# A change to a kernel

A Trainium2 kernel in raw Bass. Each change is traced through the code before it is run; then its result is given, and at the end why.

## The inputs

From the reference program:

~~~python
kernel_name = 'mk_xattn_ffn_d4_seqx_r8_9ecff3'
~~~

The reference program's inputs, by name, type and shape:

~~~text
x: float32 [16, 64, 128]
ctx_1024: float32 [16, 64, 128]
fside_1x16xSxS2_0: float32 [1, 16, 64, 64]
mask_BxS2_if0: int32 [16, 64]
mask_Bx1xSxS2_ik1: int32 [16, 1, 64, 64]
L0_xattn_Wq: float32 [128, 128]
L0_xattn_bq: float32 [128]
L0_xattn_Wk: float32 [128, 128]
L0_xattn_bk: float32 [128]
L0_xattn_Wv: float32 [128, 128]
L0_xattn_bv: float32 [128]
L0_xattn_Wo: float32 [128, 128]
L0_xattn_bo: float32 [128]
L0_ffn_gate_w: float32 [128, 8]
L0_ffn_gate_b: float32 [8]
L0_ffn_rw1: float32 [8, 128, 256]
L0_ffn_rb1: float32 [8, 256]
L0_ffn_rw2: float32 [8, 128, 256]
L0_ffn_rb2: float32 [8, 256]
L0_ffn_rw3: float32 [8, 256, 128]
L0_ffn_rb3: float32 [8, 128]
L0_ffn_sw1: float32 [2, 128, 256]
L0_ffn_sb1: float32 [2, 256]
L0_ffn_sw2: float32 [2, 128, 256]
L0_ffn_sb2: float32 [2, 256]
L0_ffn_sw3: float32 [2, 256, 128]
L0_ffn_sb3: float32 [2, 128]
L1_xattn_wqg: float32 [128]
L1_xattn_bqg: float32 [128]
L1_xattn_wkg: float32 [128]
L1_xattn_bkg: float32 [128]
L1_xattn_wvg: float32 [128]
L1_xattn_bvg: float32 [128]
L1_xattn_wql: float32 [128]
L1_xattn_bql: float32 [128]
L1_xattn_wkl: float32 [128]
L1_xattn_bkl: float32 [128]
L1_xattn_wvl: float32 [128]
L1_xattn_bvl: float32 [128]
L1_xattn_wp: float32 [128]
L1_xattn_bp: float32 [128]
L1_ffn_weight_q: int8 [128, 128]
L1_ffn_weight_scale: float32 [128]
L1_ffn_bias: float32 [128]
L2_xattn_Wk: float32 [128, 128]
L2_xattn_bk: float32 [128]
L2_xattn_Wv: float32 [128, 128]
L2_xattn_bv: float32 [128]
L2_xattn_Wq: float32 [128, 128]
L2_xattn_bq: float32 [128]
L2_xattn_Woff: float32 [80, 128]
L2_xattn_boff: float32 [80]
L2_xattn_Wo: float32 [128, 128]
L2_xattn_bo: float32 [128]
L2_ffn_scores: float32 [512, 8]
L2_ffn_expert_weights: float32 [512, 2]
L2_ffn_expert_indices: int32 [512, 2]
L2_ffn_w1: float32 [8, 128, 512]
L2_ffn_w2: float32 [8, 512, 128]
L2_ffn_bias: float32 [128]
L3_xattn_W_q: float32 [128, 128]
L3_xattn_b_q: float32 [128]
L3_xattn_W_k: float32 [128, 128]
L3_xattn_b_k: float32 [128]
L3_xattn_W_v: float32 [128, 128]
L3_xattn_b_v: float32 [128]
L3_xattn_W_o: float32 [128, 128]
L3_xattn_b_o: float32 [128]
L3_ffn_w_gate: float32 [384, 128]
L3_ffn_w_up: float32 [384, 128]
L3_ffn_w_down: float32 [128, 384]
~~~

## The kernel

This version passes the check below. Parts that the changes do not touch are left out, as marked.

~~~python
from contextlib import ExitStack
import numpy as np
import concourse.bass as bass
from concourse import mybir
P = 128
B, S, D = 16, 64, 128
T = B * S
NT = T // P
H, HD = 16, 8
NK = 5
NE, NSH, TOPK, FH = 8, 2, 2, 256
T2 = 512
# ... lines 13 to 17 left out
I32 = mybir.dt.int32
# ... lines 19 to 21 left out
ROWS = ["L0_xattn_bv", "L0_xattn_bo", "L1_xattn_wqg", "L1_xattn_wql", "L1_xattn_bqg", "L1_xattn_bql",
# ... lines 23 to 28 left out
MATS = ["L0_xattn_Wq", "L0_xattn_Wk", "L0_xattn_Wv", "L0_xattn_Wo",
        "L2_xattn_Wk", "L2_xattn_Wv", "L2_xattn_Wq", "L2_xattn_Wo",
        "L3_xattn_W_q", "L3_xattn_W_k", "L3_xattn_W_v", "L3_xattn_W_o"]
NQ = NE + NSH
C_ID = 0
# ... lines 34 to 54 left out
def row_picks():
    c = np.zeros((P, 26, P), np.float32)
    for b in range(2):
        for r in range(20):
            for part in range(3):
                c[S * b + 20 * part + r, r, S * b:S * b + S] = 1.0
                for g in range(2):
                    c[S * b + 20 * g + r, 20 + 3 * g + part, S * b + 20 * part + r] = 1.0
# ... lines 63 to 68 left out
def build(nc, A, out):
    ctx = ExitStack()
    with ctx:
        def sb(name, shape, dt=F32):
            return ctx.enter_context(nc.sbuf_tensor(name, shape, dt))
        def sem(name):
            return ctx.enter_context(nc.semaphore(name))
        V, G, PE, AC = nc.vector, nc.gpsimd, nc.tensor, nc.scalar
        const = sb("const", [P, C_END])
        rows = sb("rows", [P, len(ROWS), D])
        cols = sb("cols", [P, NC_EXP + 4 * NQ + 2])
        mats = sb("mats", [P, len(MATS), D])
        woff = sb("woff", [P, 2, S])
        x_tm = sb("x_tm", [P, NT, D])
        h_tm = sb("h_tm", [P, NT, D])
        h_fm = sb("h_fm", [P, T])
        ctx_fm = sb("ctx_fm", [P, T])
        ctx_tm = sb("ctx_tm", [P, NT, D])
        stats = sb("stats", [P, NT, 6])
        mv = sb("mv", [P, NT, 2])
        rstd = sb("rstd", [P, NT])
        kexp = sb("kexp", [P, B * 4 * S])
        v4 = sb("v4", [P, B * 8 * 32])
        arena = sb("arena", [P, 10240])
        weights = sb("weights", [P, 8192])
        ps = ctx.enter_context(nc.psum_tensor("ps", [P, 8, 512], F32))
        def row(name):
            return rows[:, ROWS.index(name), :]
# ... lines 97 to 99 left out
        def mat(name):
            return mats[:, MATS.index(name), :]
        ident = const[:, C_ID:C_ID + P]
        dve_chain, pool_chain = sem("dve_chain"), sem("pool_chain")
        chained = {"dve": 0, "pool": 0}
        def dve_link(ins):
            chained["dve"] += 1
            ins.then_inc(dve_chain, 1)
            V.wait_ge(dve_chain, chained["dve"])
        def dve_mark(ins):
            chained["dve"] += 1
            ins.then_inc(dve_chain, 1)
            return chained["dve"]
        def pool_link(ins):
# ... lines 114 to 122 stand in the diff
        b3 = sb("b3", [NQ, D])
        gate_w = sb("gate_w", [P, NE])
        gate_b = sb("gate_b", [P, NE])
        w1 = weights[:, 0:NQ * FH].rearrange("p (e h) -> p e h", e=NQ)
        w2 = weights[:, NQ * FH:2 * NQ * FH].rearrange("p (e h) -> p e h", e=NQ)
        w3 = weights[:, 2 * NQ * FH:3 * NQ * FH].rearrange("p (e k d) -> p e k d", e=NQ, k=2)
        block = ctx.enter_context(nc.Block())
        first_mats = 4
        mats0_in = sem("mats0_in")
        @block.sync
        def _(sp):
            x_rows = A["x"].rearrange("(j p) d -> p j d", p=P)
            for k in range(2):
                sp.dma_start(x_tm[:, 4 * k:4 * k + 4], x_rows[:, 4 * k:4 * k + 4]).then_inc(x_in[k], 16)
            sp.dma_start(const[:], A["const"]).then_inc(const_in, 16)
            sp.dma_start(cols[:], A["cols"]).then_inc(cols_in, 16)
            sp.dma_start(rows[:, 0:2], A["rows"][0:2].partition_broadcast(P)).then_inc(rows0_in, 16)
            sp.wait_ge(ctxf_in, 16)
            sp.wait_ge(const_in, 16)
            sp.dma_start(w1, A["moe0_w1"]).then_inc(moe0_in, 16)
            sp.dma_start(w2, A["moe0_w2"]).then_inc(moe0_in, 16)
            sp.dma_start(w3, A["moe0_w3"]).then_inc(moe0_in, 16)
# ... lines 145 to 154 stand in the diff
            act.dma_start(ctx_fm[:], A["ctx_fm"]).then_inc(ctxf_in, 16)
        cleared = sem("cleared")
        V4_CLEAR, KV_CLEAR, AB_CLEAR, V4_CLEAR_AGAIN = 1, 2, 3, 4
        table, table_set = sb("table", [P, 2]), sem("table_set")
        @block.gpsimd
        def _(pool):
            G.memset(table[:], 1.0).then_inc(table_set, 1)
            G.memset(v4[:], 0.0).then_inc(cleared, 1)
        n_sub, n_fm = [0], [0]
        stat_ready, std_ready, tr_ready = sem("var"), sem("std"), sem("hT")
        shift_ready, h_first, h_rest = sem("shift"), sem("h_first"), sem("h_rest")
        shift = sb("shift", [P, NT])
        ON_DVE = 5
        def tile_stats(j):
            return V.bn_stats(stats[:, j, :], x_tm[:, j, :])
        def layernorm(feature_major=True, between=None):
# ... lines 171 to 174 left out
            def _(dve):
                if n == 0:
                    for j in range(NT):
                        if j % 4 == 0:
                            dve.wait_ge(x_in[j // 4], 16)
# ... lines 180 to 189 left out
                for j in range(ON_DVE):
                    ins = V.tensor_scalar(h_tm[:, j, :], x_tm[:, j, :], mv[:, j, 0:1], rstd[:, j:j + 1],
# ... lines 192 to 196 left out
            def _(act):
# ... lines 198 to 203 left out
                for j in range(ON_DVE, NT):
                    ins = AC.activation(h_tm[:, j, :], x_tm[:, j, :], ACT.Identity, bias=shift[:, j:j + 1],
# ... lines 206 to 214 left out
            if feature_major:
                @block.tensor
                def _(pe):
                    if n == 0:
                        pe.wait_ge(const_in, 16)
                    for k in range(2):
                        if k == 0:
                            pe.wait_ge(h_first, n + 1)
                        else:
                            pe.wait_ge(h_rest, 2 * n + 2)
                        for j in range(4):
                            ins = PE.transpose(ps[:, 4 + k, 128 * j:128 * j + 128], h_tm[:, 4 * k + j, :], ident)
                        ins.then_inc(tr_ready, 1)
                n_fm[0] += 1
        def all_stats(tiles=range(NT)):
            for j in tiles:
                ins = tile_stats(j)
            dve_link(ins)
# ... lines 233 to 235 left out
        def wait_h_fm(eng, half=1):
            eng.wait_ge(hf_ready, 2 * n_fm[0] - 1 + half)
        k_fm = sb("k_fm", [P, T])
        q_fm = sb("q_fm", [P, T])
        o_fm = sb("o_fm", [P, T])
# ... lines 241 to 243 left out
        l2buf = sb("l2buf", [P, 8192])
        bqs = sb("bqs", [P, 2])
        bias = arena[:, 8192:9216]
        masks = arena[:, 9216:9728].bitcast(I32).rearrange("p (j k) -> p j k", j=NT)
        seen = arena[:, 9728:10240].rearrange("p (j k) -> p j k", j=NT)
        seen_scale = arena[:, 7168:7680].rearrange("p (j k) -> p j k", j=NT)
        seen_bias = l2buf[:].rearrange("p (j h k) -> p j h k", j=NT, h=H)
        def keys_values(n, layer, wk, wv, bq, bk, bv, masked, work, banks, ready, keys=None):
            s = lambda name: sem(f"{layer}_{name}")
# ... lines 253 to 257 left out
            def guard(t, width, scratch):
                tmp, tmp2, nonf = scratch[:, 0:1024], scratch[:, 1024:2048], scratch[:, 2048:3072].bitcast(I32)
# ... lines 260 to 268 left out
            def expand_keys(dve):
                dve.wait_ge(k_sb, 2)
                for k in range(2):
                    src = over(k_fm[:, 512 * k:512 * k + 512].rearrange("p (b k) -> p b k", b=8), 2, 4)
                    hm = over(over(const[:, C_HM:C_HM + 4], 2, S), 1, 8)
# ... lines 274 to 280 stand in the diff
            def guard_values(dve, half):
                dve.wait_ge(v_sb, 4)
                guard(vdup[:, 2 * half:2 * half + 2].rearrange("p i b e -> p (i b e)"), 1024, work[:, 2048:5120])
                if half == 1:
                    V.sem_inc(v_sb, 1)
            def guard_keys(dve):
                dve.wait_ge(k_sb, 2)
                guard(k_fm[:], T, work[:, 2048:5120])
# ... lines 289 to 301 left out
            def _(pe):
                ready(pe)
                if layer == "L0":
# ... lines 305 to 311 stand in the diff
                if not keys:
                    pe.wait_ge(k_sb, 2)
                for g in range(4):
                    if g >= nb:
                        pe.wait_ge(v_sb, g - nb + 1)
                    for b in range(4):
                        for h2 in range(2):
                            ins = PE.matmul(ps[64 * h2:64 * h2 + 64, banks[g % nb], 128 * b:128 * b + 128],
                                            ctx_fm[:, (4 * g + b) * S:(4 * g + b + 1) * S], mat(wv),
# ... lines 321 to 323 left out
            def _(act):
                ready(act)
                act.wait_ge(cols_in, 16)
                for k in range(0 if keys else 2):
                    act.wait_ge(k_ps, k + 1)
                    AC.activation(k_fm[:, 512 * k:512 * k + 512], ps[:, 6 + k, :], ACT.Identity,
                                  bias=col(bk)).then_inc(k_sb, 1)
            @block.vector
            def _(dve):
                ready(dve)
                dve.wait_ge(const_in, 16)
                dve.wait_ge(cols_in, 16)
                V.tensor_scalar(bqs[:, int(masked):int(masked) + 1], col(bq), 1.0 if masked else SCALE, None,
                                ALU.mult).then_inc(bq_ok, 1)
            return (kx_ready, vx_ready, bq_ok, guard), (evacuate, guard_keys, expand_keys, guard_values, spread_values, v_sb)
        def attention(n, layer, wq, wo, bo, prepared, masked, bm_ready=None):
# ... lines 340 to 343 left out
            s = lambda name: sem(f"{layer}_{name}")
# ... lines 345 to 354 left out
            o_ready, rb_ready = s("o_ps"), s("sums")
            of_ready, y_ready, y_added = s("o_fm"), s("y"), s("y_added")
            if masked:
                @block.tensor
                def _(pe):
                    pe.wait_ge(x_done, n)
                    for k in range(2):
                        wait_h_fm(pe, k)
                        PE.matmul(ps[:, 6 + k, :], mat(wq), h_fm[:, 512 * k:512 * k + 512],
                                  start=True, stop=True).then_inc(q_ps, 1)
                @block.scalar
                def _(act):
                    act.wait_ge(bq_ok, 1)
                    for k in range(2):
                        act.wait_ge(q_ps, k + 1)
                        AC.activation(q_fm[:, 512 * k:512 * k + 512], ps[:, 6 + k, :], ACT.Identity,
                                      bias=bqs[:, 1:2]).then_inc(q_sb, 1)
                @block.vector
                def _(dve):
                    for k in range(2):
                        dve.wait_ge(q_sb, k + 1)
                        guard(q_fm[:, 512 * k:512 * k + 512], 512, arena[:, 0:3072])
                        V.sem_inc(q_ok, 1)
            else:
                @block.gpsimd
                def _(pool):
                    wait_h_tm(pool)
                    pool.wait_ge(rows0_in, 16)
                    pool.wait_ge(v_sb, 4)
                    G.tensor_tensor(x_tm[:], x_tm[:], over(row(bo), 1, NT), ALU.add).then_inc(bo_added, 1)
            @block.tensor
            def _(pe):
# ... lines 387 to 406 left out
                def transposes(j):
# ... lines 408 to 410 left out
                    for k in range(2):
                        if j >= 1:
                            pe.wait_ge(pt_ready, 2 * (j - 1) + k + 1)
                        for c in range(4):
                            ins = PE.transpose(ps[:, 4 + k, 128 * c:128 * c + 128],
                                               prob[j % 3][:, (4 * k + c) * 128:(4 * k + c + 1) * 128], ident)
# ... lines 417 to 434 left out
                for t in range(NT + 3):
# ... lines 436 to 443 left out
                    if 0 <= t - 3 < NT:
                        j = t - 3
                        pe.wait_ge(of_ready, j + 1)
                        if j >= 1:
                            pe.wait_ge(y_added, j)
# ... lines 449 to 451 left out
            def _(act):
                for t in range(NT + 2):
                    if t < NT:
                        act.wait_ge(sub_ready, t + 1)
                        AC.activation(prob[t % 3], prob[t % 3], ACT.Exp).then_inc(exp_ready, 1)
                    if 0 <= t - 1 < NT:
                        j = t - 1
                        if j >= 2:
                            act.wait_ge(o_ready, j - 1)
                        for k in range(2):
                            act.wait_ge(ptT_ready, 2 * j + k + 1)
                            AC.activation(pT[j % 2][:, 512 * k:512 * k + 512], ps[:, 4 + k, :], ACT.Copy)\
                                .then_inc(pt_ready, 1)
            if masked:
# ... lines 466 to 472 stand in the diff
                        pr3 = prob[j % 3].rearrange("p (h k) -> p h k", h=H)
                        G.tensor_tensor(pr3, pr3, over(mx[:, j % 2], 2, S), ALU.subtract).then_inc(sub_ready, 1)
            @block.vector
            def _(dve):
                if masked:
                    dve.wait_ge(bm_ready, NT)
                for t in range(NT + 5):
                    if t < NT:
# ... lines 481 to 496 left out
                        else:
# ... lines 498 to 503 left out
                            for g in range(2):
                                dve.wait_ge(dve_chain, marks[g])
                                V.tensor_tensor(pr[:, g::2], sc[g], over(mx4[:, g::2], 3, S), ALU.subtract)\
                                    .then_inc(sc_read, 1)
                            dve.wait_ge(sc_read, 2 * t + 2)
                            V.sem_inc(sub_ready, 1)
# ... lines 510 to 523 left out
                    if 0 <= t - 4 < NT:
# ... lines 525 to 528 left out
                        V.tensor_tensor(x_tm[:, j], x_tm[:, j], ps[:, 7, 0:128], ALU.add).then_inc(y_added, 1)
                    if 0 <= t - 5 < NT:
                        dve.wait_ge(y_added, t - 4)
                        ins = tile_stats(t - 5)
                dve_link(ins)
                V.sem_inc(x_done, 1)
        def first_keys_values():
            s = lambda name: sem(f"L0_{name}")
# ... lines 537 to 541 left out
            def _(pe):
                pe.wait_ge(mats0_in, 16)
                pe.wait_ge(ctxf_in, 16)
                for k in range(2):
                    PE.matmul(ps[:, 6 + k, :], mat("L0_xattn_Wk"), ctx_fm[:, 512 * k:512 * k + 512],
                              start=True, stop=True).then_inc(k_ps, 1)
            def keep_keys(act):
                act.wait_ge(cols_in, 16)
# ... lines 550 to 555 left out
            def _(pe):
                def values(g):
                    for b in range(4):
                        for h2 in range(2):
                            ins = PE.matmul(ps[64 * h2:64 * h2 + 64, v_banks[g], 128 * b:128 * b + 128],
                                            ctx_fm[:, (4 * g + b) * S:(4 * g + b + 1) * S], mat("L0_xattn_Wv"),
# ... lines 562 to 592 left out
            def _(dve):
                dve.wait_ge(const_in, 16)
                dve.wait_ge(cols_in, 16)
# ... lines 596 to 602 left out
                dve.wait_ge(rows0_in, 16)
# ... lines 604 to 608 left out
        l0_q_ps, l0_q_sb = sem("L0_q_ps"), sem("L0_q_sb")
        l0 = first_keys_values()
        attention(0, "L0", "L0_xattn_Wq", "L0_xattn_Wo", "L0_xattn_bo", l0, False)
        def moe0(n):
# ... lines 613 to 621 stand in the diff
            t2 = arena[:, 192:256].rearrange("p (j e) -> p j e", j=NT)
            first = arena[:, 256:320].rearrange("p (j e) -> p j e", j=NT)
            m8 = arena[:, 320:328]
            back = arena[:, 328:336]
            gates = arena[:, 336:336 + NT * NQ].rearrange("p (j e) -> p j e", j=NT)
# ... lines 627 to 632 stand in the diff
                i = NC_EXP + which * 2 * NQ + 2 * e + k
                return cols[:, i:i + 1]
            def pick_first(src, dst):
                dve_link(V.tensor_reduce(m8, src, AX.X, ALU.max))
                dve_link(V.tensor_tensor(t2, src, over(m8, 2, NE), ALU.is_equal))
                dve_link(V.tensor_tensor(t2, t2, over(back, 1, NT), ALU.mult))
                dve_link(V.tensor_reduce(m8, t2, AX.X, ALU.max))
                dve_link(V.tensor_tensor(dst, t2, over(m8, 2, NE), ALU.is_equal))
            def logits(dve):
# ... lines 642 to 645 left out
                V.tensor_tensor(t1, lg, over(m8, 2, NE), ALU.subtract).then_inc(shifted, 1)
            def probabilities(dve):
# ... lines 648 to 650 left out
                dve_link(V.tensor_tensor(pr, pr, over(m8, 2, NE), ALU.mult))
                pick_first(pr, first)
            def second(dve):
# ... lines 654 to 657 left out
                V.tensor_tensor(gates[:, :, 0:NE], lg, first, ALU.add).then_inc(gates_ok, 1)
            @block.tensor
            def _(pe):
                def up(u):
                    e, half = units[u]
                    if u < 2:
                        wait_h_fm(pe, u)
                    t = slice(512 * half, 512 * half + 512)
# ... lines 666 to 670 left out
                    for k in range(2):
                        if u >= 1:
                            pe.wait_ge(glu_ok, 2 * (u - 1) + k + 1)
                        PE.matmul(ps[:, 2 + k, :], w2[:, e, P * k:P * k + P], h_fm[:, t], start=True, stop=True)\
# ... lines 675 to 688 stand in the diff
                for j in range(NT):
                    ins = PE.matmul(ps[:, 6, NE * j:NE * j + NE], h_fm[:, j * P:j * P + P], gate_w[:],
                                    start=True, stop=True)
                ins.then_inc(lg_ps, 1)
                for u in range(len(units)):
                    if u >= 1 and u + 1 < len(units):
                        up(u + 1)
                    if u == SHARED:
                        pe.wait_ge(gates_ok, 1)
                        for k in range(2):
# ... lines 699 to 711 stand in the diff
                    for k in range(2):
                        act.wait_ge(up_ps, 2 * u + k + 1)
                        if u >= 1:
                            act.wait_ge(glu_ok, 2 * (u - 1) + k + 1)
                        AC.activation(silu[:, k, :], ps[:, k, :], ACT.Silu, bias=bias_col(0, e, k)).then_inc(silu_ok, 1)
# ... lines 717 to 723 stand in the diff
            @block.vector
            def _(dve):
                V.tensor_scalar(back, const[:, C_IOTA:C_IOTA + NE], -1.0, float(NE), ALU.mult, ALU.add)
                dve_link(V.memset(gates, 1.0 / NSH))
# ... lines 728 to 744 stand in the diff
                        dve.wait_ge(silu_ok, 2 * u + k + 1)
                        if u >= 2:
                            dve.wait_ge(y_ps, u - 1)
                        V.scalar_tensor_tensor(out=glu[:, u % 2, k, :], in0=ps[:, 2 + k, :], scalar=bias_col(1, e, k),
                                               in1=silu[:, k, :], op0=ALU.add, op1=ALU.mult).then_inc(glu_ok, 1)
                    if u == 1:
                        logits(dve)
                    if u == 2:
# ... lines 753 to 793 stand in the diff
        @block.gpsimd
        def _(pool):
            pool.wait_ge(scales_ok, 1)
            pool_link(G.tensor_tensor(blocks, blocks, over(winv[:], 2, 32), ALU.mult))
            pool_link(G.tensor_scalar(blocks, blocks, MAGIC, -MAGIC, ALU.add, ALU.add))
            G.tensor_tensor(blocks, blocks, over(wsc[:], 2, 32), ALU.mult).then_inc(wq_ok, 1)
# ... lines 800 to 828 stand in the diff
                pool.wait_ge(kg_ok, 2 * i + 1)
                G.tensor_tensor(ka[:, i], ka[:, i], over(row(f"L1_xattn_bk{name}"), 1, NT), ALU.add)\
                    .then_inc(kg_ok, 1)
        @block.scalar
        def _(act):
            act.wait_ge(cols_in, 16)
            act.wait_ge(ctxf_in, 16)
            for i, name in enumerate(("g", "l")):
                AC.activation(va[:, i], ctx_fm[:], ACT.Identity, bias=col(f"L1_xattn_bv{name}"),
                              scale=col(f"L1_xattn_wv{name}")).then_inc(vg_ok, 1)
        layernorm()
        moe0(1)
        def keys_values_l2(pe, banks):
            wkv = mats[:, MATS.index("L2_xattn_Wk"):MATS.index("L2_xattn_Wk") + 2, :].rearrange("p a b -> p (a b)")
            bkv = over(rows[0:1, ROWS.index("L2_xattn_bk"):ROWS.index("L2_xattn_bk") + 2, :]
# ... lines 844 to 855 left out
        def keys_values_l2_blocks(act, banks):
            act.wait_ge(cleared, KV_CLEAR)
            for bank in banks:
                act.wait_ge(kv_ps, bank + 1)
                for b in range(2):
                    r = slice(S * b, S * b + S)
# ... lines 862 to 865 left out
        def channel_attention(n):
            s = lambda name: sem(f"chan_{name}")
# ... lines 868 to 877 left out
            def _(dve):
                wait_h_tm(dve)
                for i, name in enumerate(("g", "l")):
                    dve_link(V.tensor_tensor(qa[:, i], h_tm[:], over(row(f"L1_xattn_wq{name}"), 1, NT), ALU.mult))
                    V.tensor_tensor(qa[:, i], qa[:, i], over(row(f"L1_xattn_bq{name}"), 1, NT), ALU.add)\
                        .then_inc(q_ok, 1)
                dve_link(V.tensor_tensor(x_tm[:], x_tm[:], over(row("L1_xattn_bp"), 1, NT), ALU.add))
            @block.tensor
            def _(pe):
                pe.wait_ge(wq_ok, 1)
                pe.wait_ge(x_done, n)
                for k, (bank, c0, c1) in enumerate(weight_banks):
                    if k == 2:
                        pe.wait_ge(wT_ok, 1)
                    for c in range(c0, c1):
                        ins = PE.transpose(ps[:, bank, P * (c - c0):P * (c - c0) + P], wn[:, c, :], ident)
                    ins.then_inc(wT_ps, 1)
# ... lines 895 to 904 left out
                pe.wait_ge(wT_ok, 3)
# ... lines 906 to 908 left out
                for j in range(NT):
                    for half in range(2):
                        b = 2 * j + half
                        for i in range(sets):
                            ins = PE.matmul(ps[S * half:S * half + S, 4 + j // 4, P * (j % 4):P * (j % 4) + P],
                                            va[:, i, S * b:S * b + S], ab[:, B * i + NT * half + j, :],
# ... lines 915 to 918 left out
            def _(dve):
# ... lines 920 to 936 left out
                for k in range(2):
# ... lines 938 to 941 left out
                    ins = V.tensor_tensor(x_tm[:, 4 * k:4 * k + 4], x_tm[:, 4 * k:4 * k + 4], att[:, 4 * k:4 * k + 4],
                                          ALU.add)
                    dve_link(ins)
                    all_stats(range(4 * k, 4 * k + 4))
                V.sem_inc(x_done, 1)
            @block.scalar
            def _(act):
                for k, (bank, c0, c1) in enumerate(weight_banks):
                    act.wait_ge(wT_ps, k + 1)
                    AC.activation(wT[:, c0:c1, :].rearrange("p c k -> p (c k)"), ps[:, bank, 0:P * (c1 - c0)], ACT.Copy)\
                        .then_inc(wT_ok, 1)
                for i in range(sets):
                    act.wait_ge(sub_ok, i + 1)
                    AC.activation(at[:, B * i:B * i + B], at[:, B * i:B * i + B], ACT.Exp,
# ... lines 956 to 962 stand in the diff
        l3_keys = (sem("L3_k_ps"), sem("L3_k_sb"))
        def int8_linear(n):
            s = lambda name: sem(f"int8_{name}")
            xq_ok, xT_ps, xT_ok, y_ps = s("x"), s("xT_ps"), s("xT"), s("y")
            am = arena[:, 0:8]
            xs = arena[:, 8:16]
            inv = arena[:, 16:24]
            t = arena[:, 1024:2048].rearrange("p (j c) -> p j c", j=NT)
            y = arena[:, 2048:3072].rearrange("p (j c) -> p j c", j=NT)
            xq = arena[:, 3072:3584].bitcast(BF16).rearrange("p (j c) -> p j c", j=NT)
# ... lines 973 to 983 stand in the diff
                dve_link(V.tensor_reduce(am, h_tm[:], AX.X, ALU.max, apply_absolute_value=True))
                dve_link(V.tensor_scalar(xs, am, 1e-6, 1.0 / 127.0, ALU.max, ALU.mult))
# ... lines 986 to 989 left out
                dve_link(V.tensor_tensor(x_tm[:], x_tm[:], over(row("L1_ffn_bias"), 1, NT), ALU.add))
                for k in range(2):
# ... lines 992 to 996 left out
                    dve_link(V.tensor_tensor(x_tm[:, r], x_tm[:, r], y[:, r], ALU.add))
                    all_stats(range(4 * k, 4 * k + 4))
                V.sem_inc(x_done, 1)
# ... lines 1000 to 1018 left out
            def _(act):
                keys_values_l2_blocks(act, (2, 3))
                act.wait_ge(xT_ps, 1)
                AC.activation(xT, ps[:, 0, :].bitcast(BF16), ACT.Copy).then_inc(xT_ok, 1)
        int8_linear(3)
        def deformable(n):
            s = lambda name: sem(f"def_{name}")
# ... lines 1026 to 1030 left out
            v_ok, prod_ok, sc_ok, e_ok, c_ok, cT_ps, cT_ok, y_ps = (
                s("sv"), s("prod"), s("scores"), s("exp"), s("ctx"), s("ctxT_ps"), s("ctxT"), s("y"))
# ... lines 1033 to 1037 left out
            cx = l2buf[:, 2560:3584].rearrange("p (i b c) -> p i b c", i=4, b=2)
# ... lines 1039 to 1050 left out
            units = [(hg, half) for hg in range(4) for half in range(2)]
# ... lines 1052 to 1088 left out
            def _(act):
                for k in range(2):
                    act.wait_ge(q_ps, k + 1)
                    AC.activation(q_fm[:, 512 * k:512 * k + 512], ps[:, 6 + k, :], ACT.Identity,
                                  bias=col("L2_xattn_bq")).then_inc(q_sb, 1)
                for g in range(2):
                    act.wait_ge(off_ps, g + 1)
                    AC.activation(off[g], ps[:, 2 + g, :], ACT.Identity,
                                  bias=cols[:, NC_EXP + 4 * NQ + g:NC_EXP + 4 * NQ + g + 1]).then_inc(off_sb, 1)
                    if g == 0:
                        for k in range(2):
                            act.wait_ge(l3_keys[0], k + 1)
                            AC.activation(k_fm[:, 512 * k:512 * k + 512], ps[:, k, :], ACT.Identity,
                                          bias=col("L3_xattn_b_k")).then_inc(l3_keys[1], 1)
            def positions(eng, E, link, g, pairs, done):
# ... lines 1104 to 1108 left out
                eng.wait_ge(scales_ok, 2)
# ... lines 1110 to 1126 left out
            def _(pool):
                positions(pool, G, pool_link, 0, slice(4, 8), parts1_ok)
                positions(pool, G, pool_link, 1, slice(0, 8), parts1_ok)
            @block.vector
            def _(dve):
                positions(dve, V, dve_link, 0, slice(0, 4), parts_ok)
                dve.wait_ge(qt_ps, 1)
                for c in range(4):
                    src = ps[:, c // 2, 256 * (c % 2):256 * (c % 2) + 256].rearrange("p (b h d) -> p h b d", b=2, h=H)
                    bias = over(row("L2_xattn_bq").rearrange("p (h d) -> p h d", h=H), 2, 2)
                    ins = V.tensor_tensor(qt[:, c], src, bias, ALU.add)
                ins.then_inc(qt_ok, 1)
                wait_h_tm(dve)
                dve_link(V.tensor_tensor(x_tm[:], x_tm[:], over(row("L2_xattn_bo"), 1, NT), ALU.add))
# ... lines 1141 to 1144 left out
            def _(pe):
                def broadcast(u, c):
                    hg, half = units[u]
# ... lines 1148 to 1154 left out
                def sample(w):
                    u, i = w // 2, w % 2
                    hg, half = units[u]
# ... lines 1158 to 1279 left out
            def _(dve):
# ... lines 1281 to 1349 left out
                V.sem_inc(x_done, 1)
        @block.tensor
        def _(pe):
            pe.wait_ge(picks_ok, 1)
        deformable(4)
        moe2_in = sem("moe2_in")
        bias_in, bm_ready, bm_done = sem("bias_in"), sem("bias_seen"), sem("bias_ready")
# ... lines 1357 to 1360 left out
        def moe2(n, beside_experts, beside_gelu):
            s = lambda name: sem(f"moe2_{name}")
            up_ps, g_ok, y_ps, y_added, gates_ok = s("up_ps"), s("gelu"), s("y"), s("y_added"), s("gates")
# ... lines 1364 to 1366 left out
            gates = arena[:, 4192:4224].rearrange("p (j e) -> p j e", j=4)
            layernorm()
            @block.vector
            def _(dve):
# ... lines 1371 to 1385 left out
                for e in range(NE):
                    dve.wait_ge(y_ps, e + 1)
                    if e >= 1:
                        dve.wait_ge(y_added, e)
# ... lines 1390 to 1393 left out
                    ins.then_inc(y_added, 1)
                    beside_experts(dve, e)
                dve.wait_ge(y_added, NE)
# ... lines 1397 to 1399 left out
                V.sem_inc(x_done, 1)
            @block.tensor
            def _(pe):
# ... lines 1403 to 1412 left out
                def down(e):
                    pe.wait_ge(g_ok, 4 * e + 4)
                    if e >= 2:
                        pe.wait_ge(y_added, e - 1)
# ... lines 1417 to 1427 left out
            def _(act):
                for e in range(NE):
                    if e >= 2:
                        act.wait_ge(y_ps, e - 1)
                    for k in range(4):
                        act.wait_ge(up_ps, 4 * e + k + 1)
                        AC.activation(hid[:, e % 2, k, :], ps[:, k, :], ACT.Gelu).then_inc(g_ok, 1)
                    beside_gelu(act, e)
        @block.sync
        def _(sp):
            sp.wait_ge(x_done, 2)
            sp.dma_start(m2w1, A["moe2_w1"]).then_inc(moe2_in, 16)
            sp.dma_start(m2w2, A["moe2_w2"]).then_inc(moe2_in, 16)
            sp.dma_start(idx[:], A["moe2_idx"]).then_inc(moe2_in, 16)
            sp.dma_start(gw[:], A["moe2_gw"]).then_inc(moe2_in, 16)
        @block.gpsimd
        def _(pool):
            pool.wait_ge(x_done, 5)
            G.memset(v4[:], 0.0).then_inc(cleared, 1)
        @block.sync
        def _(sp):
            sp.wait_ge(x_done, 5)
            sp.dma_start(masks, A["attn_mask"].rearrange("(j p) k -> p j k", p=P)).then_inc(bias_in, 16)
            for b in range(2):
                sp.dma_start(bias[S * b:S * b + S].rearrange("p (h k) -> p h k", h=H),
                             A["attn_bias"].rearrange("h q k -> q h k")).then_inc(bias_in, 16)
# ... lines 1454 to 1486 left out
        def _(pool):
            pen = arena[:, 7680:8192].rearrange("p (j k) -> p j k", j=NT)
            for i, j in enumerate(seen_order):
                pool.wait_ge(bm_ready, i + 1)
                G.tensor_tensor(seen_bias[:, j], seen_bias[:, j], over(pen[:, j], 1, H), ALU.add)\
                    .then_inc(bm_done, 1)
# ... lines 1493 to 1498 left out
        def ffn3(n):
            s = lambda name: sem(f"ffn3_{name}")
# ... lines 1501 to 1529 left out
            def _(pe):
                def maximum(m):
                    pe.wait_ge(col_ok, m + 1)
                    PE.matmul(ps[:, 7, 0:P], amax.broadcast_to([P, P]), ident, start=True, stop=True).then_inc(all_ps, 1)
                maximum(X)
                pe.wait_ge(wT_ok, 3)
# ... lines 1536 to 1657 left out
        out_done = sem("out_done")
        @block.sync
        def _(sp):
            for k in range(2):
                sp.wait_ge(halves_done, k + 1)
                sp.dma_start(out.rearrange("(j p) d -> p j d", p=P)[:, 4 * k:4 * k + 4], x_tm[:, 4 * k:4 * k + 4])\
                    .then_inc(out_done, 16)
            sp.wait_ge(out_done, 32)
def kernel(**inputs):
# ... lines 1667 to 1677 left out
    woff = np.zeros((P, 2, S), np.float32)
# ... lines 1679 to 1708 left out
    arrays, A = {}, {}
    for name, v in send.items():
        v = np.ascontiguousarray(v)
        arrays[f"in_{name}"] = v
        A[name] = nc.dram_tensor(f"in_{name}", v.shape, mybir.dt.from_np(v.dtype), kind="ExternalInput").ap()
# ... lines 1714 to 1717 left out
~~~

## The check

Each version is built for the chip and then run in the instruction-level simulator with its race detector on. The run must end, and the outputs must be finite and agree with the reference within bounds. A version can fail by a data race, a semaphore race, a deadlock, NaN or inf, wrong values, a read of memory that it has not written, or a refusal by the build. The simulator fills memory that was never written with NaN and refuses most reads of bytes that still belong to an earlier tile.

## Change 1, to the kernel above

~~~diff
--- before.py
+++ after.py
@@ -114,9 +114,9 @@
             chained["pool"] += 1
             ins.then_inc(pool_chain, 1)
             G.wait_ge(pool_chain, chained["pool"])
-        x_in, const_in, ctxf_in, ctxt_in = [sem("x_in0"), sem("x_in1")], sem("const_in"), sem("ctxf_in"), sem("ctxt_in")
-        rows_in, cols_in, mats_in = sem("rows_in"), sem("cols_in"), sem("mats_in")
-        rows0_in = sem("rows0_in")
+        x_in, const_in, ctxf_in, rest_in = [sem("x_in0"), sem("x_in1")], sem("const_in"), sem("ctxf_in"), sem("rest_in")
+        cols_in, rows0_in = sem("cols_in"), sem("rows0_in")
+        REST = 16 * 11
         moe0_in = sem("moe0_in")
         x_done = sem("x_done")
         hf_ready = sem("hf_ready")
@@ -145,10 +145,10 @@
             sp.dma_start(b3[:], A["moe0_b3"]).then_inc(moe0_in, 16)
             sp.dma_start(gate_w[:], A["gate_w"]).then_inc(moe0_in, 16)
             sp.dma_start(gate_b[:], A["gate_b"].partition_broadcast(P)).then_inc(moe0_in, 16)
-            sp.dma_start(rows[:, 2:], A["rows"][2:].partition_broadcast(P)).then_inc(rows_in, 16)
-            sp.dma_start(ctx_tm[:], A["ctx"].rearrange("(j p) d -> p j d", p=P)).then_inc(ctxt_in, 16)
-            sp.dma_start(mats[:, first_mats:], A["mats"][:, first_mats:]).then_inc(mats_in, 16)
-            sp.dma_start(woff[:], A["woff"]).then_inc(mats_in, 16)
+            sp.dma_start(rows[:, 2:], A["rows"][2:].partition_broadcast(P)).then_inc(rest_in, 16)
+            sp.dma_start(ctx_tm[:], A["ctx"].rearrange("(j p) d -> p j d", p=P)).then_inc(rest_in, 16)
+            sp.dma_start(mats[:, first_mats:], A["mats"][:, first_mats:]).then_inc(rest_in, 16)
+            sp.dma_start(woff[:], A["woff"]).then_inc(rest_in, 16)
         @block.scalar
         def _(act):
             act.dma_start(mats[:, 0:first_mats], A["mats"][:, 0:first_mats]).then_inc(mats0_in, 16)
@@ -274,7 +274,7 @@
                     ins = V.tensor_tensor(kx[:, 8 * k:8 * k + 8], src, hm, ALU.mult)
                 ins.then_inc(kx_ready, 1)
             def evacuate(dve, g):
-                dve.wait_ge(rows_in, 16)
+                dve.wait_ge(rest_in, REST)
                 dve.wait_ge(v_ps, g + 1)
                 V.tensor_tensor(vdup[:, g], ps[:, banks[g % nb], :].rearrange("p (b e) -> p b e", b=4),
                                 over(row(bv), 1, 4), ALU.add).then_inc(v_sb, 1)
@@ -305,7 +305,7 @@
                     pe.wait_ge(ctxf_in, 16)
                     pe.wait_ge(mats0_in, 16)
                 else:
-                    pe.wait_ge(mats_in, 32)
+                    pe.wait_ge(rest_in, REST)
                 for k in range(0 if keys else 2):
                     PE.matmul(ps[:, 6 + k, :], mat(wk), ctx_fm[:, 512 * k:512 * k + 512],
                               start=True, stop=True).then_inc(k_ps, 1)
@@ -466,7 +466,7 @@
                 @block.gpsimd
                 def _(pool):
                     wait_h_tm(pool)
-                    pool.wait_ge(rows_in, 16)
+                    pool.wait_ge(rest_in, REST)
                     pool_link(G.tensor_tensor(x_tm[:], x_tm[:], over(row(bo), 1, NT), ALU.add))
                     for j in range(NT):
                         pool.wait_ge(mx_ready, j + 1)
@@ -613,9 +613,8 @@
             s = lambda name: sem(f"moe0_{name}")
             lg_ps, gates_ok, gT_ps, gT_ok = s("logits"), s("gates"), s("gatesT"), s("gatesT_sb")
             shifted, powered = s("less_max"), s("exp")
-            by_ps = s("bias_ps")
             up_ps, silu_ok, glu_ok, y_ps, y_added = s("up_ps"), s("silu"), s("glu"), s("y_ps"), s("y_added")
-            lin_ps = s("lin_ps")
+            lin_ps, spread_in, sum_ok, x_ps = s("lin_ps"), s("gates_spread"), s("sums"), s("x_ps")
             lg = arena[:, 0:64].rearrange("p (j e) -> p j e", j=NT)
             pr = arena[:, 64:128].rearrange("p (j e) -> p j e", j=NT)
             t1 = arena[:, 128:192].rearrange("p (j e) -> p j e", j=NT)
@@ -627,6 +626,10 @@
             gT = arena[0:NQ, 512:512 + T]
             silu = arena[:, 2048:2048 + 1024].rearrange("p (k t) -> p k t", k=2)
             glu = arena[:, 4096:4096 + 2048].rearrange("p (i k t) -> p i k t", i=2, k=2)
+            gates_dram = nc.dram_tensor("gates_T", (NQ, T), F32, kind="Internal").ap()
+            weighed = arena[:, 1536:2048]
+            total = arena[:, 3072:4096].rearrange("p (h t) -> p h t", h=2)
+            gate_rows = [arena[:, 6144 + T * i:6144 + T * i + T] for i in range(4)]
             units = [(e, half) for e in (*range(NE, NQ), *range(NE)) for half in range(2)]
             SHARED = 2 * NSH
             def bias_col(which, e, k):
@@ -675,14 +678,21 @@
                             .then_inc(lin_ps, 1)
                 def down(u):
                     e, half = units[u]
-                    pe.wait_ge(glu_ok, 2 * u + 2)
                     if u >= 2:
                         pe.wait_ge(y_added, u - 1)
-                    for t in range(4):
-                        for k in range(2):
-                            ins = PE.matmul(ps[:, 4 + u % 2, P * t:P * t + P], glu[:, u % 2, k, P * t:P * t + P],
-                                            w3[:, e, k, :], start=(k == 0), stop=(k == 1))
+                    for k in range(2):
+                        pe.wait_ge(glu_ok, 2 * u + k + 1)
+                        ins = PE.matmul(ps[:, 4 + u % 2, :], w3[:, e, k, :], glu[:, u % 2, k, :],
+                                        start=(k == 0), stop=(k == 1))
                     ins.then_inc(y_ps, 1)
+                def turn_back(half):
+                    pe.wait_ge(sum_ok, half + 1)
+                    for j in range(4 * half, 4 * half + 4):
+                        PE.matmul(ps[:, 6 + half, P * (j % 4):P * (j % 4) + P], gT[:, j * P:j * P + P], b3[:],
+                                  start=True, stop=False)
+                        ins = PE.matmul(ps[:, 6 + half, P * (j % 4):P * (j % 4) + P],
+                                        total[:, half, P * (j % 4):P * (j % 4) + P], ident, start=False, stop=True)
+                    ins.then_inc(x_ps, 1)
                 pe.wait_ge(moe0_in, 96)
                 up(0)
                 up(1)
@@ -699,13 +709,19 @@
                             for j in range(4):
                                 ins = PE.transpose(ps[0:NQ, 6 + k, P * j:P * j + P], gates[:, 4 * k + j, :], ident)
                             ins.then_inc(gT_ps, 1)
-                        pe.wait_ge(gT_ok, 2)
-                        for k in range(2):
-                            for j in range(4):
-                                ins = PE.matmul(ps[:, 6 + k, P * j:P * j + P],
-                                                gT[:, (4 * k + j) * P:(4 * k + j + 1) * P], b3[:], start=True, stop=True)
-                            ins.then_inc(by_ps, 1)
                     down(u)
+                turn_back(0)
+                turn_back(1)
+            @block.sync
+            def _(sp):
+                sp.wait_ge(gT_ok, 2)
+                sp.dma_start(gates_dram, gT[:]).then_inc(spread_in, 16)
+                sp.wait_ge(spread_in, 16)
+                for e in range(NE):
+                    if e >= 4:
+                        sp.wait_ge(y_added, SHARED + 2 * (e - 4) + 2)
+                    sp.dma_start(gate_rows[e % 4], gates_dram[e].partition_broadcast(P)).then_inc(spread_in, 16)
+                    sp.wait_ge(spread_in, 16 * e + 32)
             @block.scalar
             def _(act):
                 for u, (e, half) in enumerate(units):
@@ -717,7 +733,7 @@
                     if u == 1:
                         act.wait_ge(shifted, 1)
                         AC.activation(pr, t1, ACT.Exp).then_inc(powered, 1)
-                    if u == SHARED + 1:
+                    if u == SHARED:
                         for k in range(2):
                             act.wait_ge(gT_ps, k + 1)
                             AC.activation(gT[:, 512 * k:512 * k + 512], ps[0:NQ, 6 + k, :], ACT.Copy).then_inc(gT_ok, 1)
@@ -728,17 +744,21 @@
                 dve.wait_ge(moe0_in, 96)
                 def accumulate(u):
                     e, half = units[u]
-                    if u == SHARED:
-                        dve.wait_ge(gates_ok, 1)
                     dve.wait_ge(y_ps, u + 1)
-                    if u >= 2:
+                    y = ps[:, 4 + u % 2, :]
+                    if u < 2:
+                        V.tensor_scalar(total[:, half], y, 1.0 / NSH, None, ALU.mult).then_inc(y_added, 1)
+                    elif u < SHARED:
                         dve.wait_ge(y_added, u - 1)
-                    for t in range(4):
-                        j = 4 * half + t
-                        ins = V.scalar_tensor_tensor(out=x_tm[:, j], in0=ps[:, 4 + u % 2, P * t:P * t + P],
-                                                     scalar=gates[:, j, e:e + 1], in1=x_tm[:, j],
-                                                     op0=ALU.mult, op1=ALU.add)
-                    ins.then_inc(y_added, 1)
+                        V.scalar_tensor_tensor(out=total[:, half], in0=y, scalar=1.0 / NSH, in1=total[:, half],
+                                               op0=ALU.mult, op1=ALU.add).then_inc(y_added, 1)
+                    else:
+                        dve.wait_ge(spread_in, 16 * e + 32)
+                        dve.wait_ge(y_added, u)
+                        dve_link(V.tensor_tensor(weighed, y, gate_rows[e % 4][:, 512 * half:512 * half + 512], ALU.mult))
+                        ins = V.tensor_tensor(total[:, half], total[:, half], weighed, ALU.add).then_inc(y_added, 1)
+                    if u >= len(units) - 2:
+                        V.sem_inc(sum_ok, 1)
                 for u, (e, half) in enumerate(units):
                     for k in range(2):
                         dve.wait_ge(lin_ps, 2 * u + k + 1)
@@ -753,41 +773,36 @@
                         probabilities(dve)
                     if u == 3:
                         second(dve)
-                    if u == SHARED + 1:
-                        dve.wait_ge(y_added, SHARED - 1)
-                        for k in range(2):
-                            dve.wait_ge(by_ps, k + 1)
-                            dve_link(V.tensor_tensor(x_tm[:, 4 * k:4 * k + 4], x_tm[:, 4 * k:4 * k + 4],
-                                                     ps[:, 6 + k, :].rearrange("p (j d) -> p j d", j=4), ALU.add))
                     if u >= 2:
                         accumulate(u - 2)
                     if u == 8:
                         input_scales(dve)
                 accumulate(len(units) - 2)
-                dve.wait_ge(y_added, len(units) - 1)
-                all_stats(range(4))
                 accumulate(len(units) - 1)
-                dve.wait_ge(y_added, len(units))
-                all_stats(range(4, NT))
+                for half in range(2):
+                    x4 = x_tm[:, 4 * half:4 * half + 4]
+                    dve.wait_ge(x_ps, half + 1)
+                    dve_link(V.tensor_tensor(x4, x4, ps[:, 6 + half, :].rearrange("p (j d) -> p j d", j=4), ALU.add))
+                    all_stats(range(4 * half, 4 * half + 4))
                 V.sem_inc(x_done, 1)
         wn = sb("wn", [P, 9, P])
         wT = sb("wT", [P, 9, P])
         halves_done = sem("halves_done")
-        ffn3_in, scales_ok, wq_ok, wT_ps, wT_ok = (sem("ffn3_in"), sem("scales"), sem("ffn3_w"), sem("ffn3_wT_ps"),
+        scales_ok, wq_ok, wT_ps, wT_ok = (sem("scales"), sem("ffn3_w"), sem("ffn3_wT_ps"),
                                                     sem("ffn3_wT"))
         blocks = wn[:].rearrange("p c (g i) -> p (c g) i", i=32)
         wsc, winv = sb("wsc", [P, 36]), sb("winv", [P, 36])
         @block.sync
         def _(sp):
             for i, name in enumerate(("w_gate", "w_up")):
-                sp.dma_start(wn[:, 3 * i:3 * i + 3, :], A[name].rearrange("(c p) i -> p c i", p=P)).then_inc(ffn3_in, 16)
-            sp.dma_start(wn[:, 6:9, :], A["w_down"].rearrange("p (c i) -> p c i", c=3)).then_inc(ffn3_in, 16)
+                sp.dma_start(wn[:, 3 * i:3 * i + 3, :], A[name].rearrange("(c p) i -> p c i", p=P)).then_inc(rest_in, 16)
+            sp.dma_start(wn[:, 6:9, :], A["w_down"].rearrange("p (c i) -> p c i", c=3)).then_inc(rest_in, 16)
         def input_scales(dve):
-            dve.wait_ge(ffn3_in, 48)
+            dve.wait_ge(rest_in, REST)
             dve_link(V.tensor_reduce(wsc[:], blocks, AX.X, ALU.max, apply_absolute_value=True))
             dve_link(V.tensor_scalar(wsc[:], wsc[:], 1.0 / 7.0, 1e-12, ALU.mult, ALU.max))
             V.reciprocal(winv[:], wsc[:]).then_inc(scales_ok, 1)
-            dve.wait_ge(mask_in, 32)
+            dve.wait_ge(rest_in, REST)
             dve_link(V.tensor_reduce(sinv[:], mask_sb[:], AX.X, ALU.add))
             dve_link(V.tensor_scalar(sign[:], sinv[:], -1.0, float(S - 1), ALU.mult, ALU.add))
             V.reciprocal(sinv[:], sign[:]).then_inc(scales_ok, 1)
@@ -800,29 +815,28 @@
         mask_sb = sb("mask_sb", [P, NT, S], I32)
         picks_b = sb("picks_b", [P, 26, P], BF16)
         sign, sinv = sb("sign", [P, NT]), sb("sinv", [P, NT])
-        mask_in, picks_in, picks_ok = sem("mask_in"), sem("picks_in"), sem("picks_ok")
+        picks_ok = sem("picks_ok")
         kv_ps, kv_ok = sem("def_kv_ps"), sem("def_kv")
         kv = kexp[:].rearrange("p (j h v b d) -> p j h v b d", j=NT, h=H, v=2, b=2)
         @block.sync
         def _(sp):
-            sp.dma_start(l2buf[:, 0:26 * P], A["picks"]).then_inc(picks_in, 16)
+            sp.dma_start(l2buf[:, 0:26 * P], A["picks"]).then_inc(rest_in, 16)
             for b in range(2):
                 sp.dma_start(mask_sb[S * b:S * b + S],
-                             A["mask"].rearrange("(j b) s -> b j s", b=2)[b].partition_broadcast(S)).then_inc(mask_in, 16)
+                             A["mask"].rearrange("(j b) s -> b j s", b=2)[b].partition_broadcast(S)).then_inc(rest_in, 16)
         ab = l2buf[:, 0:4096].rearrange("p (m c) -> p m c", c=P)
         ka = l2buf[:, 4096:6144].rearrange("p (s j c) -> p s j c", s=2, j=NT)
         va = l2buf[:, 6144:8192].rearrange("p (s t) -> p s t", s=2)
         kg_ok, vg_ok = sem("chan_k"), sem("chan_v")
         @block.gpsimd
         def _(pool):
-            pool.wait_ge(picks_in, 16)
+            pool.wait_ge(rest_in, REST)
             G.tensor_copy(picks_b[:].rearrange("p a b -> p (a b)"), l2buf[:, 0:26 * P]).then_inc(picks_ok, 1)
             pool.wait_ge(x_done, 1)
             G.memset(kexp[:], 0.0).then_inc(cleared, 1)
             pool.wait_ge(picks_ok, 1)
             G.memset(l2buf[:, 0:4096], 0.0).then_inc(cleared, 1)
-            pool.wait_ge(ctxt_in, 16)
-            pool.wait_ge(rows_in, 16)
+            pool.wait_ge(rest_in, REST)
             for i, name in enumerate(("g", "l")):
                 G.tensor_tensor(ka[:, i], ctx_tm[:], over(row(f"L1_xattn_wk{name}"), 1, NT), ALU.mult)\
                     .then_inc(kg_ok, 1)
@@ -956,7 +970,6 @@
                                   scale=float(D) ** -0.5).then_inc(e_ok, 1)
                 keys_values_l2_blocks(act, (0, 1))
         channel_attention(2)
-        wq8_in = sem("wq8_in")
         wq8 = sb("wq8", [P, P], I32)
         wq8b = sb("wq8b", [P, P], BF16)
         ident_b = sb("ident_b", [P, P], BF16)
@@ -973,11 +986,11 @@
             xT = arena[:, 3584:4096].bitcast(BF16)
             @block.sync
             def _(sp):
-                sp.dma_start(wq8[:], A["wq8"]).then_inc(wq8_in, 16)
+                sp.dma_start(wq8[:], A["wq8"]).then_inc(rest_in, 16)
             layernorm(feature_major=False)
             @block.vector
             def _(dve):
-                dve.wait_ge(wq8_in, 16)
+                dve.wait_ge(rest_in, REST)
                 V.tensor_copy(wq8b[:], wq8[:])
                 V.tensor_copy(ident_b[:], ident)
                 wait_h_tm(dve)
~~~

### Trace

1. Hunks in order.
- Semaphores: `rows_in`, `mats_in`, `ctxt_in` go; `rest_in` and `REST = 16 * 11` = 176 come.
- Sync loads of `rows[:, 2:]`, `ctx_tm`, `mats[:, first_mats:]`, `woff` now raise `rest_in`.
- `evacuate`, the PE else-branch of `keys_values` and the masked pool block wait for `rest_in` at `REST`.
- moe0: new `spread_in`, `sum_ok`, `x_ps`; `gates_dram` in DRAM; `weighed` arena 1536:2048, `total` 3072:4096, `gate_rows` 6144:10240.
- PE: `down` writes feature-major into bank 4 + u % 2; `turn_back` uses banks 6 and 7; the `by_ps` matmuls go.
- Sync: new block writes `gates_dram` and loads eight gate rows.
- ACT: the gT copy moves from u = 5 to u = 4.
- DVE: `accumulate` works into `total`; the final add into `x_tm` waits for `x_ps`.
- `wn`, `picks`, mask and `wq8` loads raise `rest_in`; their consumers wait for `REST`.

2. The count behind `REST`. Four DMAs in the first sync block give 64. The `w_gate`, `w_up`, `w_down` loads make seven, 112. `A["picks"]` makes eight, the two mask loads ten, 160. `sp.dma_start(wq8[:], A["wq8"]).then_inc(rest_in, 16)` is the eleventh, 176. The constant matches, and every printed waiter asks for the full total, so no partial fill can satisfy one. The count is consistent, but it makes each waiter depend on the `wq8` load.

3. New arena areas. `gT` covers columns 512:1536, `weighed` 1536:2048, `silu` 2048:3072, `total` 3072:4096, `glu` 4096:6144, and four gate rows of 1024 run from 6144 to exactly 10240, the arena's width. There is no overlap among these. The early small tensors end at 336 + 80 = 416, below `gT`.

4. PSUM for `down`. One matmul has N = 512 fp32, exactly one bank of 2 KiB. `start=(k == 0)` opens the group and k = 1 adds over the same columns. At u = 4 the output is bank 4, after `pe.wait_ge(y_added, 3)`, so unit 2 has been read. The shape fits the rule that the Trainium skill's PSUM page gives for one matmul output. In `turn_back` each column group of 128 is opened and closed by two adjacent matmuls before the next one opens, so clearing the bank's bits cuts into no open sum.

5. Does the earlier gT copy on ACT lock against PE? ACT at u = 4 issues both `silu_ok` increments first, then waits for `gT_ps`. PE at u = 4 issues `up(5)`, which needs glu of unit 4, which needs that silu; then `gates_ok`, raised in `second(dve)` at u = 3. Then the transposes run and ACT proceeds. No cycle arises there.

6. Gate row slots, first trips. `units` has 4 shared entries and 16 expert entries, 20 in all; `SHARED` = 4. Sync waits for `gT_ok` 2, writes `gates_dram`, and waits for `spread_in` 16. Row e = 0 brings 32, which `accumulate(4)` awaits with 16 * 0 + 32. Rows 1, 2, 3 bring 48, 64, 80. Each load is awaited before the next is issued, so the values are unambiguous, and the DRAM read follows the full completion of the DRAM write, as the DMA page of the Trainium skill requires.

7. Later trips. For e = 4 sync needs `y_added` >= 4 + 0 + 2 = 6: units 4 and 5 (expert 0) are done with slot 0. For e = 5 it needs 8, for e = 6 it needs 10, for e = 7 it needs 12. The slot protection itself is right.

8. Where does the `wq8` load stand on the sync queue relative to these waits? The text order is: first sync block, the `wn` loads, the picks and mask loads, then `moe0(1)` with the new sync block, then `channel_attention(2)`, then `int8_linear(3)` with the `wq8` load. The sync engine has one instruction stream with one program counter, and a semaphore wait is done on the issuing sequencer, so `wq8` is not issued until the e = 7 wait for `y_added` 12 and the last `spread_in` wait have passed. Before sync reaches moe0's block, ten loads have been issued: `rest_in` can reach 160.

9. Who must reach `y_added` 12? DVE does, in program order. At u = 2 it runs `accumulate(0)`; at u = 8 it runs `accumulate(6)`, the seventh increment. Directly after stands `if u == 8: input_scales(dve)`, whose first line is now `dve.wait_ge(rest_in, REST)`, 176. Only `wq8` can lift 160 to 176.

10. The meeting point by hand. DVE stands at u = 8 with `y_added` = 7. Sync passes e = 4 (needs 6), loads it, `spread_in` = 96, then stands at e = 5 needing 8. `y_added` 8 comes from `accumulate(7)` at DVE's u = 9, after the wait. DVE waits for sync's `wq8`; sync waits for DVE's next accumulate. Formerly `input_scales` waited for `ffn3_in` 48 and `mask_in` 32, all issued before moe0, and moe0 had no sync block. No other printed line raises `rest_in`. The cycle is closed.

11. Can anything earlier stop or fail the run? The pool waits for `rest_in` before `picks_ok`, but the pool block awaiting `scales_ok` stands ahead of it in text; both lie behind the same lock. L0 uses `rows0_in`, `mats0_in`, `ctxf_in`, which are untouched, and its unmasked pool add keeps `rows0_in`. Layer 0 can therefore reach moe0.

12. The sum handoff. `V.tensor_tensor(total...).then_inc(y_added, 1)` is followed by `V.sem_inc(sum_ok, 1)` with no wait for `y_added`. The Trainium skill's PSUM page says a sequencer-only increment may fire while the engine instruction is in flight. PE's `turn_back` awaits only `sum_ok` before reading `total`. This is a possible data race, but at units 18 and 19, far behind u = 8.

13. Weighing. The lock of step 10 holds on every schedule and lies before the unordered handoff of step 12. The forecast is a hang with DVE on `rest_in` at 160 and sync on `y_added` at 7.

Verdict before the run: it deadlocks (chance of passing: 2 in 100).

### Result

The version deadlocked.

~~~text
DeadlockException: Deadlock detected!
simulate(): machine quiescent with 25 timeline(s) still parked — deadlock:
  core 0 I-1123: parked on SemWait { wait: SyncWait { sync_type: semaphore, id: 160, ant_name: Some("moe0_glu"), wait_mode: sem_ge_imm, wait_value: Some(19), wait_reg: None }, receive_overhead_ns: 29 }
  core 0 I-1288: parked on SemWait { wait: SyncWait { sync_type: semaphore, id: 162, ant_name: Some("moe0_y_added"), wait_mode: sem_ge_imm, wait_value: Some(8), wait_reg: None }, receive_overhead_ns: 0 }
  core 0 I-1364: parked on SemWait { wait: SyncWait { sync_type: semaphore, id: 160, ant_name: Some("moe0_glu"), wait_mode: sem_ge_imm, wait_value: Some(19), wait_reg: None }, receive_overhead_ns: 8 }
  core 0 I-1565: parked on SemWait { wait: SyncWait { sync_type: semaphore, id: 106, ant_name: Some("rest_in"), wait_mode: sem_ge_imm, wait_value: Some(176), wait_reg: None }, receive_overhead_ns: 7 }
[cut]
~~~

## Trying a fix

Steps 8 to 10: I-1565 waits for `rest_in` 176, I-1288 for `moe0_y_added` 8. The `wq8` load must be issued before moe0's sync waits, keeping `REST`. Step 12's early `sum_ok` also needs a wait for `y_added`. The message is cut.

~~~diff
--- before.py
+++ after.py
@@ -759,4 +759,5 @@
                         ins = V.tensor_tensor(total[:, half], total[:, half], weighed, ALU.add).then_inc(y_added, 1)
                     if u >= len(units) - 2:
+                        dve.wait_ge(y_added, u + 1)
                         V.sem_inc(sum_ok, 1)
                 for u, (e, half) in enumerate(units):
@@ -814,4 +815,5 @@
             G.tensor_tensor(blocks, blocks, over(wsc[:], 2, 32), ALU.mult).then_inc(wq_ok, 1)
         mask_sb = sb("mask_sb", [P, NT, S], I32)
+        wq8 = sb("wq8", [P, P], I32)
         picks_b = sb("picks_b", [P, 26, P], BF16)
         sign, sinv = sb("sign", [P, NT]), sb("sinv", [P, NT])
@@ -822,4 +824,5 @@
         def _(sp):
             sp.dma_start(l2buf[:, 0:26 * P], A["picks"]).then_inc(rest_in, 16)
+            sp.dma_start(wq8[:], A["wq8"]).then_inc(rest_in, 16)
             for b in range(2):
                 sp.dma_start(mask_sb[S * b:S * b + S],
@@ -971,5 +974,4 @@
                 keys_values_l2_blocks(act, (0, 1))
         channel_attention(2)
-        wq8 = sb("wq8", [P, P], I32)
         wq8b = sb("wq8b", [P, P], BF16)
         ident_b = sb("ident_b", [P, P], BF16)
@@ -985,7 +987,4 @@
             xq = arena[:, 3072:3584].bitcast(BF16).rearrange("p (j c) -> p j c", j=NT)
             xT = arena[:, 3584:4096].bitcast(BF16)
-            @block.sync
-            def _(sp):
-                sp.dma_start(wq8[:], A["wq8"]).then_inc(rest_in, 16)
             layernorm(feature_major=False)
             @block.vector
~~~

All eleven loads now precede moe0's first sync wait, so `rest_in` reaches 176 without DVE. The count and SBUF total stay the same, and `wq8` has its own buffer. The waits for `y_added` 19 and 20 order each finished half of `total` before `turn_back`. The remaining risk is a fault hidden behind the deadlock, likely in left-out arena users; the printed handoffs of `gT`, gate rows and banks look ordered. Chance of passing: 86 in 100.

The patched version passed the check.

The run confirms that the deadlock is gone with `REST` still 176; the patched version was not run on a chip. Moving the load cures the cycle. The `wq8` load gives up its place behind moe0's gate-row loads. The `y_added` wait in front of `V.sem_inc(sum_ok, 1)` closes step 12's gap by the code, but no run tested that hunk alone. `turn_back` could instead wait for `y_added` directly.

## Why change 1 failed

The rule comes from the code: a wait for a semaphore's full total must not stand ahead, on one engine, of work that the last increment depends on. Before the change `wq8` had its own semaphore, `wq8_in`, awaited in `int8_linear`, so its late place on the sync stream held up no earlier layer. A chip would be harmed too: each engine's stream waits in order, and the code closes the cycle on every schedule.

The trace in hindsight. Steps 8 to 10 decided it; the result confirms the two thresholds. The values 160 and 7 are counted from the code, since the message prints only thresholds. Step 11's claim that layer 0 reaches moe0 rested partly on left-out lines; the parked moe0 waits settle it. Step 12's bare `V.sem_inc(sum_ok, 1)` was not reached in the failing run. In the patched version DVE waits for `y_added` at 19 and 20 in front of it.

To carry over. When several load semaphores are merged into one with a full-total threshold, find the last load in its queue's order, and check that no wait in front of it depends on an engine already parked on that total.
